# A change to a kernel

A Trainium2 kernel in raw Bass. Each change is traced through the code before it is run; then its result is given, and at the end why.

## The inputs

The reference program's inputs, by name, type and shape:

~~~text
x: float32 [128, 64, 128]
ctx_1024: float32 [128, 64, 128]
mask_BxS2_ik0: int32 [128, 64]
L0_xattn_ln_m_w: float32 [128]
L0_xattn_ln_m_b: float32 [128]
L0_xattn_ln_l_w: float32 [128]
L0_xattn_ln_l_b: float32 [128]
L0_xattn_Wq: float32 [128, 1024]
L0_xattn_Wk: float32 [128, 1024]
L0_xattn_Wv: float32 [128, 1024]
L0_xattn_Wo: float32 [1024, 128]
L0_ffn_gate_w: float32 [128, 8]
L0_ffn_w1: float32 [8, 128, 64]
L0_ffn_w3: float32 [8, 128, 64]
L0_ffn_w2: float32 [8, 64, 128]
L0_ffn_ws1: float32 [128, 128]
L0_ffn_ws3: float32 [128, 128]
L0_ffn_ws2: float32 [128, 128]
~~~

## The kernel

This version passes the check below. Parts that the changes do not touch are left out, as marked.

~~~python
import concourse.bass as bass
from concourse import mybir
from contextlib import ExitStack
def xattn_moe_ffn_kernel(nc, x, ctx, mask, ln_m_w, ln_m_b, ln_l_w, ln_l_b, Wq, Wk, Wv, Wo,
                         gate_w, w1, w3, w2, ws1, ws3, ws2, out):
    fp32 = mybir.dt.float32
    f32r = mybir.dt.float32r
    ALU = mybir.AluOpType
    ACT = mybir.ActivationFunctionType
    AX = mybir.AxisListType
    P = 128
    B, S, D = x.shape
    INNER = Wq.shape[1]
    DH = 64
    H = INNER // DH
    E, _, FH = w1.shape
    EPS = 1e-5
    SCALE = float(DH) ** -0.5
    BIG = 1e30
    GB = 4
    NG = B // GB
    GT = GB * S
    HALVES = 2 * GB
    PAIRS = 4
    NT = E * FH // P
    TT = GT // P
    QUAD = 32
    es = ExitStack()
    with es:
        def sb(name, shape, dt=fp32):
            return es.enter_context(nc.sbuf_tensor(name, shape, dt))
        def sem(name):
            return es.enter_context(nc.semaphore(name))
# ... lines 34 to 40 left out
        ln_b_bc = sb("ln_b_bc", [P, D])
        ident = sb("ident", [P, P])
        before = sb("before", [P, E, E])
        var_mul = sb("var_mul", [P, 1])
        var_add = sb("var_add", [P, 1])
        minus_half = sb("minus_half", [P, GB])
        eps_col = sb("eps_col", [P, 1])
        kv_raw = [sb(f"kv_raw{n}", [P, GB, D]) for n in range(2)]
        kv_bn = sb("kv_bn", [P, GB, 6])
        kv_mv = sb("kv_mv", [P, GB, 2])
        kv_ve = sb("kv_ve", [P, GB])
        kv_r = sb("kv_r", [P, GB])
        kv_n = sb("kv_n", [P, GB, D])
        kv_f = [sb(f"kv_f{n}", [P, GB, D]) for n in range(3)]
        kvT = [sb(f"kvT{n}", [P, GB, P]) for n in range(2)]
        latT_hi = [sb(f"latT_hi{n}", [P, GB, S], f32r) for n in range(2)]
        latT_lo = [sb(f"latT_lo{n}", [P, GB, S], f32r) for n in range(2)]
        tT = sb("tT", [P, GB, H, S])
        mask_raw = [sb(f"mask_raw{n}", [P, GB, S], mybir.dt.int32) for n in range(2)]
        mask_add = [sb(f"mask_add{n}", [P, GB, P]) for n in range(2)]
        logits = [sb(f"logits{n}", [P, PAIRS, P]) for n in range(2)]
        neg_max = [sb(f"neg_max{n}", [P, PAIRS]) for n in range(2)]
        probs = [sb(f"probs{n}", [P, P // QUAD, PAIRS, QUAD]) for n in range(4)]
        denom = [sb(f"denom{n}", [P, PAIRS]) for n in range(4)]
        rdenom = [sb(f"rdenom{n}", [P, PAIRS]) for n in range(4)]
        probsT = [sb(f"probsT{n}", [P, PAIRS * P]) for n in range(2)]
        probsT_dram = [nc.dram_tensor(f"probsT_dram{n}", [P, PAIRS * P], fp32, kind="Internal").ap() for n in range(3)]
        pT = [sb(f"pT{n}", [P, PAIRS * P]) for n in range(3)]
        attnT = sb("attnT", [P, GT])
        x_res = [sb(f"x_res{n}", [P, TT, D]) for n in range(2)]
        x1 = [sb(f"x1_{n}", [P, TT, D]) for n in range(2)]
        x1_bn = sb("x1_bn", [P, TT, 6])
        x1_mv = sb("x1_mv", [P, TT, 2])
        x1_ve = sb("x1_ve", [P, TT])
        x1_r = sb("x1_r", [P, TT])
        x2 = sb("x2", [P, TT, D])
        x2T = sb("x2T", [P, GT])
        x2T_hi = sb("x2T_hi", [P, GT], f32r)
# ... lines 79 to 87 left out
        g_keep = sb("g_keep", [P, TT, E])
        g_sum = sb("g_sum", [P, TT])
        g_rsum = sb("g_rsum", [P, TT])
        g_dense = sb("g_dense", [P, TT, QUAD])
        g_denseT = sb("g_denseT", [P, TT, QUAD])
        gates = sb("gates", [P, NT, GT])
        gates_dram = nc.dram_tensor("gates_dram", [E, GT], fp32, kind="Internal").ap()
        h_tanh = sb("h_tanh", [P, GT])
        h_silu = sb("h_silu", [P, GT])
        h = [sb(f"h{n}", [P, NT + 1, GT]) for n in range(2)]
        out_sb = [sb(f"out_sb{n}", [P, TT, D]) for n in range(2)]
        with ExitStack() as setup_only:
            def su(name, shape):
                return setup_only.enter_context(nc.sbuf_tensor(name, shape, fp32))
            wq_raw = su("wq_raw", [P, INNER])
            wk_raw = su("wk_raw", [P, INNER])
            wv_raw = su("wv_raw", [P, INNER])
            wo_raw = su("wo_raw", [P, H // 2, D])
            wT = [su(f"wT{n}", [P, H // 2, D]) for n in range(3)]
            su("unused", [P, 5 * H * DH])
            w13_stage = [su(f"w13_stage{n}", [P, (NT + 1) * P]) for n in range(2)]
        cT_hi = [sb(f"cT_hi{n}", [P, GB, 2, PAIRS * P], f32r) for n in range(2)]
        cT_lo = [sb(f"cT_lo{n}", [P, GB, 2, PAIRS * P], f32r) for n in range(2)]
        banks = [es.enter_context(nc.psum_tensor(f"bank{n}", [P, 512], fp32)) for n in range(8)]
        T_ps, WY_ps, H_ps, X_ps = banks[3:7]
        C_ps = (banks[1], banks[2])
        S_ps = (banks[0], banks[7])
        W_ps, Y_ps = WY_ps[:, 0:GT], WY_ps[:, GT:2 * GT]
        kv_loaded = [sem(f"kv_loaded{n}") for n in range(2)]
        mask_loaded = [sem(f"mask_loaded{n}") for n in range(2)]
        x_res_loaded = [sem(f"x_res_loaded{n}") for n in range(2)]
        wqk_loaded = sem("wqk_loaded")
# ... lines 120 to 134 left out
        kv_step = sem("kv_step")
        kvT_in_psum = sem("kvT_in_psum")
# ... lines 137 to 141 left out
        mask_ready = sem("mask_ready")
        S_in_psum = sem("S_in_psum")
        logits_ready = sem("logits_ready")
        exp_done = sem("exp_done")
        rdenom_ready = sem("rdenom_ready")
        probs_ready = sem("probs_ready")
        probsT_ready = sem("probsT_ready")
        probsT_stored = [sem(f"probsT_stored{n}") for n in range(3)]
        pT_loaded = [sem(f"pT_loaded{n}") for n in range(3)]
        C_in_psum = sem("C_in_psum")
        cT_hi_ready = sem("cT_hi_ready")
        cT_lo_ready = sem("cT_lo_ready")
        W_in_psum = sem("W_in_psum")
        attnT_ready = sem("attnT_ready")
        attn_in_psum = sem("attn_in_psum")
        x1_step = sem("x1_step")
        x2_step = sem("x2_step")
        x2T_in_psum = sem("x2T_in_psum")
        x2T_ready = sem("x2T_ready")
        x2T_hi_ready = sem("x2T_hi_ready")
        x2T_lo_ready = sem("x2T_lo_ready")
        gate_in_psum = sem("gate_in_psum")
# ... lines 164 to 168 left out
        tanh_done = sem("tanh_done")
        silu_done = sem("silu_done")
        h_prod_done = sem("h_prod_done")
        h_routed_done = sem("h_routed_done")
        y_in_psum = sem("y_in_psum")
        out_ready = sem("out_ready")
        last_y_in_psum = sem("last_y_in_psum")
        last_sum = sem("last_sum")
        GATE_STEPS = 12
        KV_STEPS = 6
        X2_STEPS = 4
        PROJ_HEADS = (0, 2, 4, 6, 8, 12, 16)
        HT = NT + 1
        LAST = NG + 1
        END_PROJ_HEADS = (0, 2, 4, 6, 8, 16, 16)
        block = es.enter_context(nc.Block())
        def after(eng, semaphore, count):
            if not isinstance(count, int) or count > 0:
                eng.wait_ge(semaphore, count)
        def frames(eng, frame, first=-2):
            for i in range(first, NG + 3):
                frame(i // 2, i % 2)
        def has(j, c, first, last):
            return not isinstance(j, int) or first <= 2 * j + c <= last
        def bank_heads(q):
            return slice(8 * (q // 2) + q % 2, 8 * (q // 2) + 8, 2)
        def has_half(s):
            return 0 <= s < HALVES * NG
        def query_chunk(j, p, k):
            ahead = 1 if k >= 1 else 0
            return ((k + 7) % HALVES, ahead) if has(j, p, -ahead, NG - 1 - ahead) else None
        def query_chunk_before(j, p, k):
            if k == 0:
                return (6, 0) if has(j, p, 0, NG - 1) else None
            return query_chunk(j, p, k - 1)
        def head_columns(cT, hd):
            hh, r, odd = hd // 8, hd % 8 // 2, hd % 2
            return cT.rearrange("p b t (o a r q) -> p b t o a r q", o=2, a=2, r=PAIRS)[:, :, hh, odd, :, r, :]
        def query_bank(c, i):
            return H_ps if i < 0 and c % 2 else T_ps
        def proj_heads(i, k):
            ends = END_PROJ_HEADS if i == NG else PROJ_HEADS
            return range(ends[k], ends[k + 1])
        def x1_of(i):
            return x_res[(i - 1) % 2] if i == NG else x1[(i - 1) % 2]
        def attn_half(i):
            return 5 if i == NG else 6
        def x1_half(i):
            return 5 if i == NG else 7
        def ffn_bank(i, r):
            return S_ps[0] if i == LAST and r in (0, 2) else H_ps
        def last_bank(r, a=0):
            return (C_ps[0], C_ps[1], T_ps, S_ps[1], X_ps)[NT if r == NT else 2 * (r % 2) + a]
        def last_cols(r, t):
            return slice(GT * (r // 2) + D * t, GT * (r // 2) + D * (t + 1))
        def ffn_tile(j, p, k):
            i = 2 * j + p
            if not has(j, p, 2, NG + 1):
                return None
            if k == 1:
                return NT, HT * (i - 2)
            return (k - 2, HT * (i - 2) + k - 1) if 2 <= k <= 5 else None
        @block.sync
        def _(sp):
            def load_kv(j, c):
                g, par = 2 * j + c, c % 2
                after(sp, kv_step, KV_STEPS * (g - 2) + 3)
                sp.dma_start(kv_raw[par][0:S, :, :], ctx[bass.ds(GB * g, GB), :, :].rearrange("b s d -> s b d")
                             ).then_inc(kv_loaded[par], 16)
                sp.dma_start(kv_raw[par][S:P, :, :], x[bass.ds(GB * g, GB), :, :].rearrange("b s d -> s b d")
                             ).then_inc(kv_loaded[par], 16)
            def load_mask(j, c):
                g, par = 2 * j + c, c % 2
                after(sp, mask_ready, g - 1)
                sp.dma_start(mask_raw[par][:, :, :], mask[bass.ds(GB * g, GB), :].partition_broadcast(P)
                             ).then_inc(mask_loaded[par], 16)
            for dst, src in ((wq_raw, Wq), (wk_raw, Wk)):
                sp.dma_start(dst[:, :], src).then_inc(wqk_loaded, 16)
# ... lines 247 to 251 left out
            for n, (w, ws) in enumerate(((w1, ws1), (w3, ws3))):
                stage = w13_stage[n]
                sp.dma_start(stage[:, 0:NT * P].rearrange("p (e f) -> p e f", e=E),
                             w.rearrange("e d f -> d e f")).then_inc(ffn_w_loaded, 16)
                sp.dma_start(stage[:, NT * P:HT * P], ws).then_inc(ffn_w_loaded, 16)
            sp.dma_start(w2_sb[:, 0:NT, :], w2.rearrange("(i e) f d -> (e f) i d", e=2)).then_inc(ffn_w_loaded, 16)
            sp.dma_start(w2_sb[:, NT, :], ws2).then_inc(ffn_w_loaded, 16)
            sp.dma_start(gate_sb[:, :], gate_w).then_inc(ffn_w_loaded, 16)
            def store_probs(s):
                n = s % 3
                sp.wait_ge(probsT_ready, s + 1)
                after(sp, pT_loaded[n], 64 * (s // 3))
                sp.dma_start(probsT_dram[n], probsT[s % 2][:, :]).then_inc(probsT_stored[n], 16)
            def load_probs(s):
                n = s % 3
                sp.wait_ge(probsT_stored[n], 16 * (s // 3 + 1))
                after(sp, C_in_psum, s - 2)
                for c in range(P // QUAD):
                    sp.dma_start(pT[n][QUAD * c:QUAD * (c + 1), :].rearrange("k (a f) -> k a f", a=P // QUAD),
                                 probsT_dram[n].rearrange("(a k) (c f) -> c k a f", a=P // QUAD, c=P // QUAD)[c]
                                 ).then_inc(pT_loaded[n], 16)
            def frame(j, p):
                i = 2 * j + p
                for k in range(HALVES):
                    e = HALVES * i + k
                    if has_half(e - 1):
# ... lines 278 to 305 left out
            def store_out(i):
                after(sp, out_ready, i - 2)
                sp.dma_start(out.rearrange("b s d -> (b s) d")[bass.ds(GT * (i - 3), GT), :].rearrange("(t q) d -> q t d", q=P),
                             out_sb[(i - 1) % 2][:, :, :]).then_inc(out_stored[(i - 1) % 2], 16)
# ... lines 310 to 313 left out
        def _(pool):
            for n, (ap, value) in enumerate((
# ... lines 316 to 319 left out
                    (mask_add[0][:, :, :], 0.0), (mask_add[1][:, :, :], 0.0))):
                nc.gpsimd.memset(ap, value).then_inc(const_set, 1)
                pool.wait_ge(const_set, n + 1)
            nc.gpsimd.affine_select(out=ident[:, :], in_=ident[:, :], compare_op=ALU.not_equal, fill=1.0,
                                    base=0, pattern=[[-1, P]], channel_multiplier=1).then_inc(consts_ready, 1)
            nc.gpsimd.affine_select(out=before[:, :, :], in_=before[:, :, :], compare_op=ALU.is_gt, fill=0.0,
                                    base=0, pattern=[[1, E], [-1, E]], channel_multiplier=0).then_inc(const_set, 1)
            def keys(j, c, steps):
                g, par = 2 * j + c, c % 2
                step = KV_STEPS * g
                if 1 in steps:
                    pool.wait_ge(kv_mv_done, g + 1)
                    nc.gpsimd.tensor_scalar(kv_ve[:, :], kv_mv[:, :, 1], var_mul[:, 0:1], var_add[:, 0:1],
                                            ALU.mult, ALU.add).then_inc(kv_step, 1)
                    pool.wait_ge(kv_step, step + 1)
                    nc.gpsimd.tensor_tensor(kv_r[:, :], kv_ve[:, :], minus_half[:, :], ALU.pow).then_inc(kv_step, 1)
                if 3 in steps:
                    pool.wait_ge(kv_step, step + 2)
                    nc.gpsimd.tensor_tensor(kv_n[:, :, :], kv_raw[par][:, :, :],
                                            kv_mv[:, :, 0].unsqueeze(2).broadcast_to([P, GB, D]),
                                            ALU.subtract).then_inc(kv_step, 1)
                if 4 in steps:
                    pool.wait_ge(kv_step, step + 3)
                    nc.gpsimd.tensor_tensor(kv_n[:, :, :], kv_n[:, :, :], kv_r[:, :].unsqueeze(2).broadcast_to([P, GB, D]),
                                            ALU.mult).then_inc(kv_step, 1)
                if 5 in steps:
                    pool.wait_ge(kv_step, step + 4)
                    if isinstance(j, int) and g == 0:
                        pool.wait_ge(ln_w_loaded, 64)
                    nc.gpsimd.tensor_tensor(kv_n[:, :, :], kv_n[:, :, :],
                                            ln_w_bc[:, :].unsqueeze(1).broadcast_to([P, GB, D]), ALU.mult).then_inc(kv_step, 1)
                if 6 in steps:
                    pool.wait_ge(kv_step, step + 5)
                    after(pool, C_in_psum, HALVES * (g - 2))
                    nc.gpsimd.tensor_tensor(kv_f[g % 3][:, :, :], kv_n[:, :, :],
                                            ln_b_bc[:, :].unsqueeze(1).broadcast_to([P, GB, D]), ALU.add).then_inc(kv_step, 1)
            def center(i):
                step = X2_STEPS * (i - 1)
                after(pool, x2T_in_psum, i - 1)
                nc.gpsimd.tensor_tensor(x2[:, :, :], x1_of(i)[:, :, :],
                                        x1_mv[:, :, 0].unsqueeze(2).broadcast_to([P, TT, D]),
                                        ALU.subtract).then_inc(x2_step, 1)
                pool.wait_ge(x2_step, step + 3)
                nc.gpsimd.tensor_tensor(x2[:, :, :], x2[:, :, :], x1_r[:, :].unsqueeze(2).broadcast_to([P, TT, D]),
                                        ALU.mult).then_inc(x2_step, 1)
            def frame(j, p):
                i = 2 * j + p
                for k in range(HALVES):
                    e = HALVES * i + k
                    if has_half(e):
                        n = e % 4
                        pool.wait_ge(rdenom_ready, e + 1)
                        by_pair = probs[n][:, :, :, :].rearrange("p c r k -> p r c k")
                        nc.gpsimd.tensor_tensor(by_pair, by_pair,
                                                rdenom[n][:, :].unsqueeze(2).unsqueeze(3).broadcast_to([P, PAIRS, P // QUAD, QUAD]),
                                                ALU.mult).then_inc(probs_ready, 1)
                    if k in (2, 3) and has(j, p, 3, NG + 1):
                        if k == 2:
                            pool.wait_ge(gates_loaded, 32 * (i - 2))
                            pool.wait_ge(h_prod_done, HT * (i - 2))
                        for r in (0, 1) if k == 2 else (2, 3):
                            nc.gpsimd.tensor_tensor(h[1 - p][:, r, :], h[1 - p][:, r, :], gates[:, r, :],
                                                    ALU.mult).then_inc(h_routed_done, 1)
                    if k == 0 and has(j, p, 2, NG):
                        center(i - 1)
                    if has(j, p, -2, NG - 3):
                        keys(j, p + 2, {3: (1, 2), 4: (3,), 5: (4,), 6: (5,), 7: (6,)}.get(k, ()))
                    if k == x1_half(i) and has(j, p, 1, NG):
                        step = X2_STEPS * (i - 1)
                        pool.wait_ge(x1_step, 3 * i)
                        nc.gpsimd.tensor_scalar(x1_ve[:, :], x1_mv[:, :, 1], 1.0, eps_col[:, 0:1],
                                                ALU.mult, ALU.add).then_inc(x2_step, 1)
                        pool.wait_ge(x2_step, step + 1)
                        nc.gpsimd.tensor_tensor(x1_r[:, :], x1_ve[:, :], minus_half[:, 0:TT],
                                                ALU.pow).then_inc(x2_step, 1)
# ... lines 395 to 398 left out
        def _(act):
            nc.scalar.dma_start(wv_raw[:, :], Wv).then_inc(wvo_loaded, 16)
            nc.scalar.dma_start(wo_raw[:, :, :], Wo.rearrange("(c p) n -> p c n", p=P)).then_inc(wvo_loaded, 16)
            for n in (1, 3, 5):
                act.wait_ge(wT_in_psum, n + 1)
                nc.scalar.copy(wT[n // 2][:, 4:8, :], banks[n][:, :].rearrange("p (c d) -> p c d", c=4)
                               ).then_inc(wT_act_ready, 1)
            for q in range(8):
                act.wait_ge(MV_in_psum, q + 1)
                nc.scalar.mul(MV_hi[q // 4][:, bank_heads(q % 4), :], banks[q][:, :].rearrange("p (h d) -> p h d", h=4),
                              -SCALE if q < 4 else 1.0).then_inc(MV_hi_ready, 1)
            def project(i):
                act.wait_ge(W_in_psum, i)
                after(act, attn_in_psum, i - 1)
                nc.scalar.copy(attnT[:, :], W_ps).then_inc(attnT_ready, 1)
            def frame(j, p):
                i = 2 * j + p
                for k in range(HALVES):
# ... lines 417 to 420 left out
                    if tile is not None:
                        n = tile[1]
                        act.wait_ge(H_in_psum, n + 1)
                        after(act, silu_done, n)
                        nc.scalar.activation(h_tanh[:, :], ffn_bank(i, tile[0])[:, 0:GT], ACT.Tanh, scale=0.5).then_inc(tanh_done, 1)
                    chunk = query_chunk_before(j, p, k)
                    if chunk is not None:
                        c, ahead = chunk
                        act.wait_ge(t_in_psum, e + 7)
                        after(act, S_in_psum, HALVES * (i + ahead - 1) + (4 if c < 4 else 8))
                        nc.scalar.copy(tT[:, :, 2 * c:2 * c + 2, :].rearrange("p b h q -> p h b q"),
                                       query_bank(c, e - 1)[:, :].rearrange("p (h b q) -> p h b q", h=2, b=GB)).then_inc(t_ready, 1)
                    if has_half(e - 4):
                        c = e - 4
                        g, kl = c // HALVES, c % HALVES
                        act.wait_ge(C_in_psum, c + 1)
                        if kl == 0:
                            after(act, W_in_psum, g - 1)
                        nc.scalar.copy(cT_hi[g % 2][:, kl % 4, kl // 4, :], C_ps[c % 2][:, :]).then_inc(cT_hi_ready, 1)
                    if k == 2 and has(j, p, 2, NG + 1):
                        act.wait_ge(gate_in_psum, i - 1)
                        after(act, gate_step, GATE_STEPS * (i - 3) + 1)
                        nc.scalar.activation(g_exp[:, :, :], X_ps[:, 0:TT * E].rearrange("p (t e) -> p t e", e=E),
                                             ACT.Exp, scale=-1.0).then_inc(gate_exp_done, 1)
                    if k == attn_half(i) and has(j, p, 1, NG - 1):
                        project(i)
                    if k == 1 and has(j, p, 2, NG + 1):
                        act.wait_ge(x2T_in_psum, i - 1)
                        after(act, gate_in_psum, i - 2)
                        nc.scalar.copy(x2T[:, :], X_ps[:, 0:GT]).then_inc(x2T_ready, 1)
                        after(act, H_in_psum, HT * (i - 2))
                        nc.scalar.copy(x2T_hi[:, :], X_ps[:, 0:GT]).then_inc(x2T_hi_ready, 1)
                    if k == 0 and has(j, p, -1, NG - 2):
                        act.wait_ge(kvT_in_psum, i + 2)
                        after(act, S_in_psum, HALVES * i)
                        nc.scalar.copy(kvT[1 - p][:, :, :], X_ps[:, :].rearrange("p (b f) -> p b f", b=GB)
# ... lines 457 to 461 left out
                    if has_half(e + 1):
                        c = e + 1
                        for r in range(PAIRS):
                            act.wait_ge(logits_ready, PAIRS * c + r + 1)
                            if r == 0:
                                after(act, probsT_ready, c - 3)
# ... lines 468 to 472 left out
        def _(dve):
            def ffn_constants(k):
# ... lines 475 to 480 left out
                if k in (2, 3):
                    dve.wait_ge(dve_consts, n + 1)
                    nc.vector.tensor_tensor(w13_lo[:, n, :, :], stage, w13_hi[:, n, :, :].bitcast(fp32),
                                            ALU.subtract).then_inc(dve_consts, 1)
                if k == 4:
                    nc.vector.tensor_scalar(w2_sb[:, :, :], w2_sb[:, :, :], 0.5, None, ALU.mult).then_inc(dve_consts, 1)
            def convert_mask(j, c):
                g, par = 2 * j + c, c % 2
                dve.wait_ge(mask_loaded[par], 16 * (j + c // 2 + 1))
                after(dve, logits_ready, PAIRS * HALVES * (g - 1))
                nc.vector.tensor_scalar(mask_add[par][:, :, 0:S], mask_raw[par][:, :, :], 0.0, BIG,
                                        ALU.is_equal, ALU.mult).then_inc(mask_ready, 1)
            def gate(i, steps):
                step = GATE_STEPS * (i - 1)
                other = g_score[:, :, :].unsqueeze(2).broadcast_to([P, TT, E, E])
                own = g_score[:, :, :].unsqueeze(3).broadcast_to([P, TT, E, E])
                if 1 in steps:
                    dve.wait_ge(gate_exp_done, i)
                    nc.vector.tensor_scalar(g_one[:, :, :], g_exp[:, :, :], 1.0, None, ALU.add).then_inc(gate_step, 1)
                if 2 in steps:
                    dve.wait_ge(gate_step, step + 1)
                    nc.vector.reciprocal(g_score[:, :, :], g_one[:, :, :]).then_inc(gate_step, 1)
                if 3 in steps:
# ... lines 504 to 554 left out
            def frame(j, p):
                i = 2 * j + p
                def gate_part(*steps):
                    if has(j, p, 2, NG + 1):
                        gate(i - 1, steps)
                for k in range(HALVES):
# ... lines 561 to 574 left out
                    if has_half(e):
                        n = e % 4
                        dve.wait_ge(exp_done, PAIRS * (e + 1))
                        after(dve, probs_ready, e - 3)
                        nc.vector.reciprocal(rdenom[n][:, :], denom[n][:, :]).then_inc(rdenom_ready, 1)
# ... lines 580 to 586 left out
                    if k == (7 if i < LAST else 4) and has(j, p, 3, NG + 1):
                        dve.wait_ge(y_in_psum, i - 2)
                        after(dve, out_stored[1 - p], 16 * (j + (p - 3) // 2))
                        nc.vector.tensor_tensor(out_sb[1 - p][:, :, :], Y_ps.rearrange("p (t d) -> p t d", t=TT),
                                                x1[1 - p][:, :, :], ALU.add).then_inc(out_ready, 1)
                    if k in (3, 4) and i < LAST:
                        gate_part({3: 2, 4: 8}[k])
                    tile = ffn_tile(j, p, k - 1) if k else None
                    if tile is not None:
# ... lines 596 to 598 left out
                        nc.vector.scalar_tensor_tensor(h_silu[:, :], h_tanh[:, :], 1.0, ffn_bank(i, r)[:, 0:GT],
                                                       ALU.add, ALU.mult).then_inc(silu_done, 1)
                        dve.wait_ge(silu_done, n + 1)
                        after(dve, y_in_psum, i - 3)
                        nc.vector.tensor_tensor(h[p][:, r, :], h_silu[:, :], ffn_bank(i, r)[:, 256:256 + GT],
                                                ALU.mult).then_inc(h_prod_done, 1)
                    if k in (3, 4) and i < LAST:
                        gate_part(*{3: (3, 4), 4: (9,)}[k])
                    if k in (3, 4) and i < LAST:
                        gate_part({3: 5, 4: 10}[k])
                    if has_half(e - 4):
                        c = e - 4
                        g, kl = c // HALVES, c % HALVES
                        dve.wait_ge(cT_hi_ready, c + 1)
                        if kl == 0:
                            after(dve, W_in_psum, g - 1)
                        nc.vector.tensor_tensor(cT_lo[g % 2][:, kl % 4, kl // 4, :], C_ps[c % 2][:, :],
                                                cT_hi[g % 2][:, kl % 4, kl // 4, :].bitcast(fp32),
                                                ALU.subtract).then_inc(cT_lo_ready, 1)
                    if k in (3, 4) and i < LAST:
                        gate_part({3: 6, 4: 11}[k])
                    if k == x1_half(i) and has(j, p, 1, NG):
                        step = 3 * (i - 1)
                        dve.wait_ge(attn_in_psum, i)
                        dve.wait_ge(x_res_loaded[1 - p], 16 * (j + (p - 1) // 2 + 1))
                        after(dve, out_ready, i - 2 if i < NG else i - 3)
                        nc.vector.tensor_tensor(x1_of(i)[:, :, :], X_ps[:, 0:GT].rearrange("p (t d) -> p t d", t=TT),
                                                x_res[1 - p][:, :, :], ALU.add).then_inc(x1_step, 1)
                        dve.wait_ge(x1_step, step + 1)
                        for t in range(TT):
                            last = nc.vector.bn_stats(x1_bn[:, t, :], x1_of(i)[:, t, :])
                        last.then_inc(x1_step, 1)
                        dve.wait_ge(x1_step, step + 2)
                        after(dve, x2_step, X2_STEPS * (i - 1))
                        for t in range(TT):
                            last = nc.vector.bn_aggr(x1_mv[:, t, :], x1_bn[:, t, :])
                        last.then_inc(x1_step, 1)
                    if k == 1 and has(j, p, 2, NG + 1):
                        dve.wait_ge(x2T_hi_ready, i - 1)
                        after(dve, H_in_psum, HT * (i - 2))
                        nc.vector.tensor_tensor(x2T_lo[:, :], X_ps[:, 0:GT], x2T_hi[:, :].bitcast(fp32),
                                                ALU.subtract).then_inc(x2T_lo_ready, 1)
                    if k == 0 and has(j, p, -1, NG - 2):
                        dve.wait_ge(latT_hi_ready, i + 2)
                        after(dve, t_in_psum, HALVES * i)
                        nc.vector.tensor_tensor(latT_lo[1 - p][:, :, :],
                                                X_ps[:, :].rearrange("p (b f) -> p b f", b=GB)[:, :, S:P],
                                                latT_hi[1 - p][:, :, :].bitcast(fp32), ALU.subtract).then_inc(latT_lo_ready, 1)
                    if k == 3 and has(j, p, -1, NG - 2):
                        convert_mask(j, p + 1)
# ... lines 649 to 673 left out
            for q in range(8):
                dve.wait_ge(MV_hi_ready, q + 1)
                heads = bank_heads(q % 4)
                nc.vector.scalar_tensor_tensor(MV_lo[q // 4][:, heads, :], banks[q][:, :].rearrange("p (h d) -> p h d", h=4),
                                               -SCALE if q < 4 else 1.0, MV_hi[q // 4][:, heads, :].bitcast(fp32),
                                               ALU.mult, ALU.subtract).then_inc(MV_lo_ready, 1)
            dve.wait_ge(const_set, 12)
            frames(dve, frame, first=-1)
        @block.tensor
        def _(pe):
# ... lines 684 to 704 left out
            pe.wait_ge(MV_lo_ready, 8)
            def matmul3(dst, w_hi, w_lo, m_hi, m_lo, first=True, last=True):
                nc.tensor.matmul(dst, w_hi, m_hi, start=first, stop=False)
                nc.tensor.matmul(dst, w_hi, m_lo, start=False, stop=False)
                return nc.tensor.matmul(dst, w_lo, m_hi, start=False, stop=last)
            def expert_outputs(p, t):
                for n in range(HT):
                    last = nc.tensor.matmul(Y_ps[:, D * t:D * (t + 1)], h[1 - p][:, n, P * t:P * (t + 1)],
                                            w2_sb[:, n, :], start=n == 0, stop=n == HT - 1)
                return last
# ... lines 715 to 728 left out
            def frame(j, p):
                i = 2 * j + p
                for k in range(HALVES):
                    e = HALVES * i + k
                    if i == LAST and k == 3:
                        pe.wait_ge(h_routed_done, NT * (i - 2))
                        pe.wait_ge(out_ready, i - 3)
                        expert_outputs(p, 0)
                        expert_outputs(p, 1).then_inc(y_in_psum, 1)
                    if k == 7 and has(j, p, 3, NG):
                        expert_outputs(p, 1).then_inc(y_in_psum, 1)
                    if has_half(e - 4):
                        c = e - 4
                        g, kl = c // HALVES, c % HALVES
                        pe.wait_ge(pT_loaded[c % 3], 64 * (c // 3 + 1))
                        if kl == 0:
                            pe.wait_ge(kv_step, KV_STEPS * (g + 1))
                        after(pe, cT_lo_ready, c - 1)
                        nc.tensor.matmul(C_ps[c % 2][:, :], kv_f[g % 3][:, kl % 4, :], pT[c % 3][:, :],
                                         start=True, stop=True).then_inc(C_in_psum, 1)
                    if has_half(e + 2):
                        c = e + 2
                        g, kl = c // HALVES, c % HALVES
                        if kl == 0:
                            pe.wait_ge(kvT_ready, g + 1)
                        if kl in (0, 4):
                            pe.wait_ge(t_ready, c + 4)
                        after(pe, logits_ready, PAIRS * (c - 1))
                        for r in range(PAIRS):
# ... lines 758 to 760 left out
                        last.then_inc(S_in_psum, 1)
                    if k == 1 and has(j, p, 2, NG + 1):
                        pe.wait_ge(x2_step, X2_STEPS * (i - 1))
                        if has(j, p, -1, NG - 2):
                            pe.wait_ge(latT_lo_ready, i + 2)
                        for t in range(TT):
                            last = nc.tensor.transpose(X_ps[:, P * t:P * (t + 1)], x2[:, t, :], ident[:, :])
                        last.then_inc(x2T_in_psum, 1)
                    if k == 0 and has(j, p, -1, NG - 2):
                        pe.wait_ge(kv_step, KV_STEPS * (i + 2))
                        after(pe, x1_step, 3 * (i - 2) + 1)
                        for b in range(GB):
                            last = nc.tensor.transpose(X_ps[:, P * b:P * (b + 1)], kv_f[(i + 1) % 3][:, b, :], ident[:, :])
                        last.then_inc(kvT_in_psum, 1)
                    chunk = query_chunk(j, p, k)
                    if chunk is not None:
                        c, ahead = chunk
                        pl = (p + ahead) % 2
                        if k == 1:
                            pe.wait_ge(latT_lo_ready, i + 2)
                        after(pe, t_ready, e + 7 if i >= 0 else e + 6)
                        for n in range(2):
# ... lines 783 to 786 left out
                    if k <= 5 and has(j, p, 1, NG):
                        if k == 0:
                            pe.wait_ge(cT_lo_ready, HALVES * (i - 1) + 4)
                            after(pe, attnT_ready, i - 1)
                            after(pe, out_ready, i - 3)
                        if k == 4:
                            pe.wait_ge(cT_lo_ready, HALVES * i)
                        for hd in proj_heads(i, k):
                            last = matmul3(W_ps.rearrange("p (b a q) -> p b a q", b=GB, a=2), MV_hi[1][:, hd, :], MV_lo[1][:, hd, :],
                                           head_columns(cT_hi[1 - p][:, :, :, :], hd), head_columns(cT_lo[1 - p][:, :, :, :], hd),
                                           first=hd == 0, last=hd == H - 1)
                            if hd == H - 1:
                                last.then_inc(W_in_psum, 1)
                    if k == attn_half(i) and has(j, p, 1, NG):
                        pe.wait_ge(attnT_ready, i)
                        if has(j, p, 2, NG + 1):
                            pe.wait_ge(gate_exp_done, i - 1)
                        else:
                            pe.wait_ge(latT_lo_ready, i + 2)
                        for t in range(TT):
                            last = nc.tensor.transpose(X_ps[:, P * t:P * (t + 1)], attnT[:, P * t:P * (t + 1)], ident[:, :])
                        last.then_inc(attn_in_psum, 1)
                    if k == 6 and has(j, p, 3, NG):
                        pe.wait_ge(h_routed_done, NT * (i - 2))
                        expert_outputs(p, 0)
                    if k == 1 and has(j, p, 2, NG + 1):
# ... lines 813 to 819 left out
                    if tile is not None:
                        r, n = tile
                        after(pe, h_prod_done, n if i < LAST or r == NT else n - 1)
                        if i == LAST and r == 0:
                            pe.wait_ge(logits_ready, PAIRS * HALVES * NG)
                        if n == 0:
                            pe.wait_ge(dve_consts, 5)
# ... lines 827 to 830 left out
                    if i == LAST:
# ... lines 832 to 834 left out
                        if k >= 4:
                            if k == 4:
                                pe.wait_ge(cT_lo_ready, HALVES * NG)
                                pe.wait_ge(attnT_ready, NG)
                            last_outputs(p, k - 4)
            frames(pe, frame)
_INS = ['x', 'ctx_1024', 'mask_BxS2_ik0', 'L0_xattn_ln_m_w', 'L0_xattn_ln_m_b', 'L0_xattn_ln_l_w', 'L0_xattn_ln_l_b',
        'L0_xattn_Wq', 'L0_xattn_Wk', 'L0_xattn_Wv', 'L0_xattn_Wo', 'L0_ffn_gate_w', 'L0_ffn_w1', 'L0_ffn_w3',
        'L0_ffn_w2', 'L0_ffn_ws1', 'L0_ffn_ws3', 'L0_ffn_ws2']
def kernel(**inputs):
# ... lines 845 to 850 left out
    for name in _INS:
        a = _np.ascontiguousarray(inputs[name])
        arrays[f"in_{name}"] = a
        args.append(nc.dram_tensor(f"in_{name}", a.shape, _mybir.dt.from_np(a.dtype), kind="ExternalInput").ap())
    out = nc.dram_tensor("out_0", arrays["in_x"].shape, _mybir.dt.float32, kind="ExternalOutput").ap()
# ... lines 856 to 859 left out
~~~

## The check

Each version is built for the chip and then run in the instruction-level simulator with its race detector on. The run must end, and the outputs must be finite and agree with the reference within bounds. A version can fail by a data race, a semaphore race, a deadlock, NaN or inf, wrong values, a read of memory that it has not written, or a refusal by the build. The simulator fills memory that was never written with NaN and refuses most reads of bytes that still belong to an earlier tile.

## Change 1, to the kernel above

~~~diff
--- before.py
+++ after.py
@@ -51,7 +51,9 @@
         kv_ve = sb("kv_ve", [P, GB])
         kv_r = sb("kv_r", [P, GB])
         kv_n = sb("kv_n", [P, GB, D])
-        kv_f = [sb(f"kv_f{n}", [P, GB, D]) for n in range(3)]
+        kv_f = sb("kv_f", [P, GB, D])
+        kv_hi = [sb(f"kv_hi{n}", [P, GB, D], f32r) for n in range(2)]
+        kv_lo = [sb(f"kv_lo{n}", [P, GB, D], f32r) for n in range(2)]
         kvT = [sb(f"kvT{n}", [P, GB, P]) for n in range(2)]
         latT_hi = [sb(f"latT_hi{n}", [P, GB, S], f32r) for n in range(2)]
         latT_lo = [sb(f"latT_lo{n}", [P, GB, S], f32r) for n in range(2)]
@@ -66,6 +68,8 @@
         probsT = [sb(f"probsT{n}", [P, PAIRS * P]) for n in range(2)]
         probsT_dram = [nc.dram_tensor(f"probsT_dram{n}", [P, PAIRS * P], fp32, kind="Internal").ap() for n in range(3)]
         pT = [sb(f"pT{n}", [P, PAIRS * P]) for n in range(3)]
+        pT_hi = [sb(f"pT_hi{n}", [P, PAIRS * P], f32r) for n in range(2)]
+        pT_lo = [sb(f"pT_lo{n}", [P, PAIRS * P], f32r) for n in range(2)]
         attnT = sb("attnT", [P, GT])
         x_res = [sb(f"x_res{n}", [P, TT, D]) for n in range(2)]
         x1 = [sb(f"x1_{n}", [P, TT, D]) for n in range(2)]
@@ -94,7 +98,6 @@
         gates_dram = nc.dram_tensor("gates_dram", [E, GT], fp32, kind="Internal").ap()
         h_tanh = sb("h_tanh", [P, GT])
         h_silu = sb("h_silu", [P, GT])
-        h = [sb(f"h{n}", [P, NT + 1, GT]) for n in range(2)]
         out_sb = [sb(f"out_sb{n}", [P, TT, D]) for n in range(2)]
         with ExitStack() as setup_only:
             def su(name, shape):
@@ -104,10 +107,11 @@
             wv_raw = su("wv_raw", [P, INNER])
             wo_raw = su("wo_raw", [P, H // 2, D])
             wT = [su(f"wT{n}", [P, H // 2, D]) for n in range(3)]
-            su("unused", [P, 5 * H * DH])
+            su("unused", [P, H * DH])
             w13_stage = [su(f"w13_stage{n}", [P, (NT + 1) * P]) for n in range(2)]
-        cT_hi = [sb(f"cT_hi{n}", [P, GB, 2, PAIRS * P], f32r) for n in range(2)]
-        cT_lo = [sb(f"cT_lo{n}", [P, GB, 2, PAIRS * P], f32r) for n in range(2)]
+        cT_hi = sb("cT_hi", [P, GB, 2, PAIRS * P], f32r)
+        cT_lo = sb("cT_lo", [P, GB, 2, PAIRS * P], f32r)
+        h = [sb(f"h{n}", [P, NT + 1, GT]) for n in range(2)]
         banks = [es.enter_context(nc.psum_tensor(f"bank{n}", [P, 512], fp32)) for n in range(8)]
         T_ps, WY_ps, H_ps, X_ps = banks[3:7]
         C_ps = (banks[1], banks[2])
@@ -148,9 +152,12 @@
         probsT_ready = sem("probsT_ready")
         probsT_stored = [sem(f"probsT_stored{n}") for n in range(3)]
         pT_loaded = [sem(f"pT_loaded{n}") for n in range(3)]
+        pT_hi_ready = sem("pT_hi_ready")
+        pT_lo_ready = (sem("pT_lo_dve_ready"), sem("pT_lo_pool_ready"))
         C_in_psum = sem("C_in_psum")
         cT_hi_ready = sem("cT_hi_ready")
         cT_lo_ready = sem("cT_lo_ready")
+        W_front_done = sem("W_front_done")
         W_in_psum = sem("W_in_psum")
         attnT_ready = sem("attnT_ready")
         attn_in_psum = sem("attn_in_psum")
@@ -175,7 +182,7 @@
         last_y_in_psum = sem("last_y_in_psum")
         last_sum = sem("last_sum")
         GATE_STEPS = 12
-        KV_STEPS = 6
+        KV_STEPS = 8
         X2_STEPS = 4
         PROJ_HEADS = (0, 2, 4, 6, 8, 12, 16)
         HT = NT + 1
@@ -265,7 +272,8 @@
             def load_probs(s):
                 n = s % 3
                 sp.wait_ge(probsT_stored[n], 16 * (s // 3 + 1))
-                after(sp, C_in_psum, s - 2)
+                if s >= 3:
+                    sp.wait_ge(pT_lo_ready[(s - 3) % 2], (s - 3) // 2 + 1)
                 for c in range(P // QUAD):
                     sp.dma_start(pT[n][QUAD * c:QUAD * (c + 1), :].rearrange("k (a f) -> k a f", a=P // QUAD),
                                  probsT_dram[n].rearrange("(a k) (c f) -> c k a f", a=P // QUAD, c=P // QUAD)[c]
@@ -350,9 +358,17 @@
                                             ln_w_bc[:, :].unsqueeze(1).broadcast_to([P, GB, D]), ALU.mult).then_inc(kv_step, 1)
                 if 6 in steps:
                     pool.wait_ge(kv_step, step + 5)
-                    after(pool, C_in_psum, HALVES * (g - 2))
-                    nc.gpsimd.tensor_tensor(kv_f[g % 3][:, :, :], kv_n[:, :, :],
+                    after(pool, kvT_in_psum, g)
+                    nc.gpsimd.tensor_tensor(kv_f[:, :, :], kv_n[:, :, :],
                                             ln_b_bc[:, :].unsqueeze(1).broadcast_to([P, GB, D]), ALU.add).then_inc(kv_step, 1)
+                if 7 in steps:
+                    after(pool, C_in_psum, HALVES * (g - 1))
+                    pool.wait_ge(kv_step, step + 6)
+                    nc.gpsimd.tensor_copy(kv_hi[par][:, :, :], kv_f[:, :, :]).then_inc(kv_step, 1)
+                if 8 in steps:
+                    pool.wait_ge(kv_step, step + 7)
+                    nc.gpsimd.tensor_tensor(kv_lo[par][:, :, :], kv_f[:, :, :], kv_hi[par][:, :, :].bitcast(fp32),
+                                            ALU.subtract).then_inc(kv_step, 1)
             def center(i):
                 step = X2_STEPS * (i - 1)
                 after(pool, x2T_in_psum, i - 1)
@@ -382,6 +398,14 @@
                                                     ALU.mult).then_inc(h_routed_done, 1)
                     if k == 0 and has(j, p, 2, NG):
                         center(i - 1)
+                    if has_half(e - 3) and (e - 3) % 2 == 1:
+                        c = e - 3
+                        pool.wait_ge(pT_hi_ready, c + 1)
+                        after(pool, C_in_psum, c - 1)
+                        nc.gpsimd.tensor_tensor(pT_lo[1][:, :], pT[c % 3][:, :], pT_hi[1][:, :].bitcast(fp32),
+                                                ALU.subtract).then_inc(pT_lo_ready[1], 1)
+                    if has(j, p, 0, NG - 1):
+                        keys(j, p, {1: (7, 8)}.get(k, ()))
                     if has(j, p, -2, NG - 3):
                         keys(j, p + 2, {3: (1, 2), 4: (3,), 5: (4,), 6: (5,), 7: (6,)}.get(k, ()))
                     if k == x1_half(i) and has(j, p, 1, NG):
@@ -430,13 +454,20 @@
                         after(act, S_in_psum, HALVES * (i + ahead - 1) + (4 if c < 4 else 8))
                         nc.scalar.copy(tT[:, :, 2 * c:2 * c + 2, :].rearrange("p b h q -> p h b q"),
                                        query_bank(c, e - 1)[:, :].rearrange("p (h b q) -> p h b q", h=2, b=GB)).then_inc(t_ready, 1)
+                    if has_half(e - 3):
+                        c = e - 3
+                        act.wait_ge(pT_loaded[c % 3], 64 * (c // 3 + 1))
+                        after(act, C_in_psum, c - 1)
+                        nc.scalar.copy(pT_hi[c % 2][:, :], pT[c % 3][:, :]).then_inc(pT_hi_ready, 1)
                     if has_half(e - 4):
                         c = e - 4
                         g, kl = c // HALVES, c % HALVES
                         act.wait_ge(C_in_psum, c + 1)
                         if kl == 0:
-                            after(act, W_in_psum, g - 1)
-                        nc.scalar.copy(cT_hi[g % 2][:, kl % 4, kl // 4, :], C_ps[c % 2][:, :]).then_inc(cT_hi_ready, 1)
+                            after(act, W_front_done, g)
+                        if kl == 4:
+                            after(act, W_in_psum, g)
+                        nc.scalar.copy(cT_hi[:, kl % 4, kl // 4, :], C_ps[c % 2][:, :]).then_inc(cT_hi_ready, 1)
                     if k == 2 and has(j, p, 2, NG + 1):
                         act.wait_ge(gate_in_psum, i - 1)
                         after(act, gate_step, GATE_STEPS * (i - 3) + 1)
@@ -606,14 +637,22 @@
                         gate_part(*{3: (3, 4), 4: (9,)}[k])
                     if k in (3, 4) and i < LAST:
                         gate_part({3: 5, 4: 10}[k])
+                    if has_half(e - 3) and (e - 3) % 2 == 0:
+                        c = e - 3
+                        dve.wait_ge(pT_hi_ready, c + 1)
+                        after(dve, C_in_psum, c - 1)
+                        nc.vector.tensor_tensor(pT_lo[0][:, :], pT[c % 3][:, :], pT_hi[0][:, :].bitcast(fp32),
+                                                ALU.subtract).then_inc(pT_lo_ready[0], 1)
                     if has_half(e - 4):
                         c = e - 4
                         g, kl = c // HALVES, c % HALVES
                         dve.wait_ge(cT_hi_ready, c + 1)
                         if kl == 0:
-                            after(dve, W_in_psum, g - 1)
-                        nc.vector.tensor_tensor(cT_lo[g % 2][:, kl % 4, kl // 4, :], C_ps[c % 2][:, :],
-                                                cT_hi[g % 2][:, kl % 4, kl // 4, :].bitcast(fp32),
+                            after(dve, W_front_done, g)
+                        if kl == 4:
+                            after(dve, W_in_psum, g)
+                        nc.vector.tensor_tensor(cT_lo[:, kl % 4, kl // 4, :], C_ps[c % 2][:, :],
+                                                cT_hi[:, kl % 4, kl // 4, :].bitcast(fp32),
                                                 ALU.subtract).then_inc(cT_lo_ready, 1)
                     if k in (3, 4) and i < LAST:
                         gate_part({3: 6, 4: 11}[k])
@@ -740,12 +779,12 @@
                     if has_half(e - 4):
                         c = e - 4
                         g, kl = c // HALVES, c % HALVES
-                        pe.wait_ge(pT_loaded[c % 3], 64 * (c // 3 + 1))
+                        pe.wait_ge(pT_lo_ready[c % 2], c // 2 + 1)
                         if kl == 0:
                             pe.wait_ge(kv_step, KV_STEPS * (g + 1))
                         after(pe, cT_lo_ready, c - 1)
-                        nc.tensor.matmul(C_ps[c % 2][:, :], kv_f[g % 3][:, kl % 4, :], pT[c % 3][:, :],
-                                         start=True, stop=True).then_inc(C_in_psum, 1)
+                        matmul3(C_ps[c % 2][:, :], kv_hi[g % 2][:, kl % 4, :], kv_lo[g % 2][:, kl % 4, :],
+                                pT_hi[c % 2][:, :], pT_lo[c % 2][:, :]).then_inc(C_in_psum, 1)
                     if has_half(e + 2):
                         c = e + 2
                         g, kl = c // HALVES, c % HALVES
@@ -767,10 +806,10 @@
                             last = nc.tensor.transpose(X_ps[:, P * t:P * (t + 1)], x2[:, t, :], ident[:, :])
                         last.then_inc(x2T_in_psum, 1)
                     if k == 0 and has(j, p, -1, NG - 2):
-                        pe.wait_ge(kv_step, KV_STEPS * (i + 2))
+                        pe.wait_ge(kv_step, KV_STEPS * (i + 1) + 6)
                         after(pe, x1_step, 3 * (i - 2) + 1)
                         for b in range(GB):
-                            last = nc.tensor.transpose(X_ps[:, P * b:P * (b + 1)], kv_f[(i + 1) % 3][:, b, :], ident[:, :])
+                            last = nc.tensor.transpose(X_ps[:, P * b:P * (b + 1)], kv_f[:, b, :], ident[:, :])
                         last.then_inc(kvT_in_psum, 1)
                     chunk = query_chunk(j, p, k)
                     if chunk is not None:
@@ -793,8 +832,10 @@
                             pe.wait_ge(cT_lo_ready, HALVES * i)
                         for hd in proj_heads(i, k):
                             last = matmul3(W_ps.rearrange("p (b a q) -> p b a q", b=GB, a=2), MV_hi[1][:, hd, :], MV_lo[1][:, hd, :],
-                                           head_columns(cT_hi[1 - p][:, :, :, :], hd), head_columns(cT_lo[1 - p][:, :, :, :], hd),
+                                           head_columns(cT_hi[:, :, :, :], hd), head_columns(cT_lo[:, :, :, :], hd),
                                            first=hd == 0, last=hd == H - 1)
+                            if hd == H // 2 - 1:
+                                last.then_inc(W_front_done, 1)
                             if hd == H - 1:
                                 last.then_inc(W_in_psum, 1)
                     if k == attn_half(i) and has(j, p, 1, NG):
~~~

### Trace

1. The diff, in order.
 - `kv_f` goes from three buffers to one; `kv_hi`, `kv_lo` (f32r, two each) are new.
 - `pT_hi`, `pT_lo` (f32r, two each) are new.
 - `h` moves below the setup block; `unused` shrinks from 5·H·DH to H·DH; `cT_hi`, `cT_lo` become single buffers.
 - New semaphores are `pT_hi_ready`, `pT_lo_ready` (a pair) and `W_front_done`. `KV_STEPS` goes from 6 to 8.
 - `load_probs` waits on `pT_lo_ready` instead of `C_in_psum`.
 - Pool `keys`: step 6 waits on `kvT_in_psum`; steps 7 and 8 are new.
 - Pool frame: odd `pT_lo`, and `keys(j, p, {1: (7, 8)}...)`.
 - ACT: `pT_hi`; `cT_hi` waits per half. DVE: even `pT_lo`; `cT_lo` waits per half.
 - PE: C becomes `matmul3`; the kvT wait becomes `KV_STEPS * (i + 1) + 6`; projection reads the single `cT` and increments `W_front_done`.

2. Space. With S = 64, D = 128, GT = 256, H = 16, NT = 4 (read from the shapes used), the setup block per partition is wq, wk, wv, wo at 4 KiB each (0–16), wT 16–28, unused 28–32, w13_stage 32–37. After it come cT_hi 0–16, cT_lo 16–32, h0 32–37, h1 37–42. The region falls from 64 to 42 KiB. Outside it, kv grows by 4 KiB, pT by 8, and h takes 10 away. The total falls, so space closes.

3. Does h0 overwrite `w13_stage` while it is still read? It lies exactly over it. The first h0 write is DVE at i = 2, after `silu_done`, which follows tanh, `H_in_psum` and PE's `pe.wait_ge(dve_consts, 5)` for n == 0. The `w13_lo` subtractions that read `stage` increment `dve_consts`, and the k == 4 `w2_sb` line supplies a further one. The first part of `ffn_constants` is left out. On the printed lines the wait for 5 covers the stage readers.

4. Does cT over the raw weights and wT race with setup? ACT writes cT_hi first at e = 4, after its own `act.wait_ge(MV_in_psum, q + 1)` up to 8. DVE writes cT_lo after `MV_hi_ready` up to 8, each increment of which follows that wait. The setup PE lines are left out, but no printed line opens a hazard.

5. Operands. Pool reads and writes only SBUF in steps 7, 8 and `pT_lo`, as the Trainium skill's PSUM page requires, since GpSimd cannot reach PSUM. `kv_hi`, `kv_lo`, `pT_hi`, `pT_lo` are all f32r, so each product of `matmul3` pairs like dtypes; the output is one 512-column bank. The Trainium skill does not say how GpSimd rounds an f32r output; this is not decided here.

6. `kv_step` counting. Step 1 has two increments (`kv_ve`, `kv_r`) and steps 3, 4, 5, 6 one each, giving 6; steps 7 and 8 make 8. The constant matches the total per group. The waits are absolute, though: `step = KV_STEPS * g`, then `step + 1`, `step + 2`, and so on. These hold only if all eight increments of group g-1 come before the first of group g. Does the frame order give that?

7. Pool by hand. Steps 1 to 6 come from `if has(j, p, -2, NG - 3): keys(j, p + 2, ...)`, so group i+2 in frame i. Steps 7 and 8 come from `if has(j, p, 0, NG - 1): keys(j, p, {1: (7, 8)}...)`, so group i in frame i.
 - Frame i = -2 (j = -1, p = 0): keys with c = 2, g = 0, step = 0. k = 3 adds two, k = 4 to 7 add four. Waits are 1, 2, 3, 4, 5, all met. The step 6 wait `after(pool, kvT_in_psum, 0)` is skipped. `kv_step` = 6.
 - Frame i = -1 (j = -1, p = 1): `has(j, p, 0, NG - 1)` is false, so steps 7 and 8 do not run. keys with c = 3, g = 1, step = 8. At k = 3, `kv_ve` increments to 7, then `pool.wait_ge(kv_step, step + 1)` asks for 9.

8. Can anything else raise `kv_step` from 7 to 9? Every printed increment is in Pool's `keys`. In the passing code Pool's six per group met the absolute waits of 6·g + 1, 6·g + 2, and so on. Another engine adding to it would have let those waits pass early; the diff adds no other increment. Steps 7 and 8 of g = 0 would supply exactly the missing two, but they stand at frame 0, k = 1, later in Pool's own stream. Pool's queue is in order, so it waits on an increment behind itself. The lines calling `frames(pool, frame)` are left out, but the passing code needs frame -2 for group 0 and frame -1 for group 1, and the diff does not touch them. NG is 128 // 4 = 32; frame -1 then satisfies `-1 <= NG - 3`.

9. What the rest does then. PE at i = -1, k = 0 waits for `KV_STEPS * 0 + 6` = 6, which is met, so group 0's kvT is transposed. At i = 0 it waits for 8 + 6 = 14, never met. The probability scaling on Pool at frame 0 never runs, so `probs_ready` stays at 0 and the attention chain stops behind it.

10. Remaining places, briefly.
 - pT: `load_probs(s)` waits on `pT_lo_ready[(s-3) % 2]` at (s-3)//2 + 1; for s = 3 that is index 0, value 1, which follows `pT_hi_ready` 1, so both readers of `pT[0]` are covered.
 - `pT_hi[c % 2]` is rewritten after `C_in_psum` c-1, which covers chunk c-2.
 - cT: the front half of group g is gated by `W_front_done` g. In C layout `kl // 4` picks the half that `hd // 8` reads, so heads 0–7 read kl 0–3 and 4–7 alike only through index `o`; `t` is kept whole. Index t is `kl // 4`, and `a` or `o` sits inside the 512 columns, as `cT[:, kl % 4, kl // 4, :]` is indexed.

11. Step 10's last item needs correction. The writes index the outer t dimension by `kl // 4`; `head_columns` splits the 512 columns through the pattern `p b t (o a r q)` and selects `[:, :, hh, odd, :, r, :]` on `p b t o a r q`. There hh falls on t, odd on o, and a stays whole. So heads 0–7 read t = 0, written by kl 0–3, and `W_front_done` after head 7 does cover the front half. That access closes.

12. Weighing. The Pool wait of step 7 is reached on every schedule, in frame -1, before any `pT_hi`, `kv_hi` or cT write. No race was found ahead of it; the only doubt is a build refusal of f32r on GpSimd. The forecast is a hang: Pool waits for `kv_step` 9 with the value at 7.

Verdict before the run: it deadlocks (chance of passing: 3 in 100).

### Result

The version deadlocked.

~~~text
DeadlockException: Deadlock detected!
simulate(): machine quiescent with 58 timeline(s) still parked — deadlock:
  core 0 I-10367: parked on SemWait { wait: SyncWait { sync_type: semaphore, id: 126, ant_name: Some("latT_hi_ready"), wait_mode: sem_ge_imm, wait_value: Some(2), wait_reg: None }, receive_overhead_ns: 7 }
  core 0 I-17384: parked on SemWait { wait: SyncWait { sync_type: semaphore, id: 123, ant_name: Some("kv_step"), wait_mode: sem_ge_imm, wait_value: Some(14), wait_reg: None }, receive_overhead_ns: 29 }
~~~

## Trying a fix

Steps 7 to 9 already found it. The printed `kv_step` wait for 14 is PE's `KV_STEPS * (i + 1) + 6` at i = 0; `latT_hi_ready` 2 is DVE's wait behind it. Of 58 timelines two are printed; Pool's wait for 9 is not among them.

~~~diff
--- before.py
+++ after.py
@@ -337,4 +337,5 @@
                 step = KV_STEPS * g
                 if 1 in steps:
+                    after(pool, kv_step, step)
                     pool.wait_ge(kv_mv_done, g + 1)
                     nc.gpsimd.tensor_scalar(kv_ve[:, :], kv_mv[:, :, 1], var_mul[:, 0:1], var_add[:, 0:1],
@@ -405,6 +406,6 @@
                         nc.gpsimd.tensor_tensor(pT_lo[1][:, :], pT[c % 3][:, :], pT_hi[1][:, :].bitcast(fp32),
                                                 ALU.subtract).then_inc(pT_lo_ready[1], 1)
-                    if has(j, p, 0, NG - 1):
-                        keys(j, p, {1: (7, 8)}.get(k, ()))
+                    if has(j, p, -1, NG - 2):
+                        keys(j, p + 1, {3: (7, 8)}.get(k, ()))
                     if has(j, p, -2, NG - 3):
                         keys(j, p + 2, {3: (1, 2), 4: (3,), 5: (4,), 6: (5,), 7: (6,)}.get(k, ()))
~~~

Group i+1's steps 7 and 8 now precede group i+2's step 1, so the counts hold and the single `kv_f` is split before step 6 overwrites it. At k = 3 Pool waits for `C_in_psum` 8i; that product needs Pool's odd `pT_lo` from k = 2, already issued, whereas k = 1 would hang. The added wait orders increments across groups. Left-out `kv_step` waits and the GpSimd f32r rounding remain as risks. Chance of passing: 82 in 100.

The patched version passed the check.

The pass confirms that steps 7 and 8 in frame i at k = 3 restore the order that the absolute `kv_step` waits need; nothing was run on a chip. The patch cures the hang and keeps the change's split and buffer counts. It gives up slack: Pool at k = 3 now waits for the chunk that PE issues at its own k = 3. Whether `after(pool, kv_step, step)` is needed was not tested alone. The reading of `latT_hi_ready` as DVE's wait fits the printed `i + 2`, though left-out lines could hold another.

## Why change 1 failed

An engine with an in-order queue cannot wait for an increment that stands later in its own stream. The rule comes from the code's absolute counts plus the Trainium skill's PSUM page, which makes GpSimd's queue strict FIFO. Before the change the `keys` calls of one frame, from k = 3 to k = 7, issued all six increments of a group, so they preceded the next group's. A chip would hang too (not run).

The trace in hindsight. The forecast was right; steps 7 and 8 decided it and hold. Step 10's "heads 0–7 read kl 0–3 and 4–7 alike only through index `o`" is false: `hh` indexes t, so heads 0–7 read t = 0, kl 0–3 only. Step 10's "`t` is kept whole" is false for the same reason: `[:, :, hh, odd, :, r, :]` selects t by `hh`, and the `a` dimension is kept. Step 11 corrects both, since it puts `hh` on t and keeps a whole. Step 5's open doubt about f32r outputs on Pool is settled for this check by the patched version, which has the same operations. Steps 3 and 4 rested partly on left-out setup lines.

The trace missed a second fault behind the hang. Step 6 of group g + 1 rewrites the single `kv_f` in frame g - 1 at k = 7, before steps 7 and 8 of group g read it in frame g at k = 1. Its wait on `kvT_in_psum` covers only PE's transposes. Correcting the counts alone would have split the wrong group's rows; the patched placement avoids that, and no run showed it separately.

To carry over. When a change adds steps to a per-group counter with absolute wait values, and issues them in a different frame, list each engine's increments and waits in issue order across two groups and check that no wait needs an increment that stands behind it in the same stream. When moving such steps earlier, recheck the buffer-reuse wait too.
